# Reordering of the expert fills and gate pieces with new hidden-buffer slots, and the clearing of the block-diagonal operands moved out of setup into the first ramp step

A Trainium2 kernel in raw Bass, reviewed for correctness before it was run.

## The reference

~~~python
import numpy as np
import jax
import jax.numpy as jnp
def _softmax(x, axis=-1):
    return jax.nn.softmax(x, axis=axis)
def _gelu(x):
    return jax.nn.gelu(x, approximate=True)
def _silu(x):
    return jax.nn.silu(x)
def _sigmoid(x):
    return jax.nn.sigmoid(x)
def _layernorm(x, axis=-1, eps=1e-05):
    m = jnp.mean(x, axis=axis, keepdims=True)
    v = jnp.var(x, axis=axis, keepdims=True)
    return (x - m) / jnp.sqrt(v + eps)
def _scatter_add(tgt, idx, src, axis=0):
    return tgt.at[idx].add(src)
def _segment_sum(src, seg, n):
    return jax.ops.segment_sum(src, seg, n)
kernel_name = 'mk_flamingo_gated_d1_seqx_r8_996d9e'
def setup_inputs(seed: int=0):
    np.random.seed(seed)
    _w = jnp.asarray
    def _rec_inputs():
        import jax
        import jax.numpy as jnp
        _rk = jax.random.key(seed)
        x = 7.22e-05 + 1 * jax.random.normal(jax.random.fold_in(_rk, 1), (64, 128, 128), jnp.float32)
        _lenS = 128 - jax.random.randint(jax.random.fold_in(_rk, 7), (64,), 0, max(1, 128 // 4) + 1, jnp.int32)
        _lenS2 = 120 - jax.random.randint(jax.random.fold_in(_rk, 8), (64,), 0, max(1, 120 // 4) + 1, jnp.int32)
        _ctx_768P = jax.random.normal(jax.random.fold_in(_rk, 11), (64, 16, 96), jnp.float32)
        _ctx_768c = jax.random.dirichlet(jax.random.fold_in(_rk, 511), 0.3 * jnp.ones((16,), jnp.float32), (64, 120))
        _ctx_768t = jnp.einsum('bsk,bkd->bsd', _ctx_768c, _ctx_768P)
        _ctx_768t = _ctx_768t * jax.lax.rsqrt(jnp.mean(jnp.square(_ctx_768t)) + 1e-12) * 0.953939
        ctx_768 = -0.000191848 + 0.999787 * (_ctx_768t + 0.3 * jax.random.normal(jax.random.fold_in(_rk, 611), (64, 120, 96), jnp.float32))
        _g = jax.random.normal(jax.random.fold_in(_rk, 9001), (2, 1), jnp.float32)
        _g = jnp.sign(_g) * jnp.maximum(jnp.abs(_g), 1.0) + (_g == 0) * 1.0
        g_xattn = _g[0]
        g_ffn = _g[1]
        return (x, ctx_768, g_xattn, g_ffn)
    x, ctx_768, g_xattn, g_ffn = _rec_inputs()
    def _L0_xattn_setup():
        import math
        import jax, jax.numpy as jnp
        import numpy as np
        B, SQ, SKV = (4, 256, 256)
        D_EMBED, D_CROSS, D_ATT, N_HEADS = (128, 96, 128, 16)
        D_HEAD = D_ATT // N_HEADS
        def _split_heads(t):
            b, s, _ = t.shape
            return t.reshape(b, s, N_HEADS, D_HEAD).transpose(0, 2, 1, 3)
        key = jax.random.key(seed)
        ks = jax.random.split(key, 10)
        s_e = 1.0 / math.sqrt(D_EMBED)
        s_c = 1.0 / math.sqrt(D_CROSS)
        s_a = 1.0 / math.sqrt(D_ATT)
        return {'x': jax.random.normal(ks[0], (B, SQ, D_EMBED), jnp.float32), 'y': jax.random.normal(ks[1], (B, SKV, D_CROSS), jnp.float32), 'Wq': jax.random.normal(ks[2], (D_EMBED, D_ATT), jnp.float32) * s_e, 'bq': jax.random.normal(ks[3], (D_ATT,), jnp.float32) * 0.01, 'Wk': jax.random.normal(ks[4], (D_CROSS, D_ATT), jnp.float32) * s_c, 'bk': jax.random.normal(ks[5], (D_ATT,), jnp.float32) * 0.01, 'Wv': jax.random.normal(ks[6], (D_CROSS, D_ATT), jnp.float32) * s_c, 'bv': jax.random.normal(ks[7], (D_ATT,), jnp.float32) * 0.01, 'Wo': jax.random.normal(ks[8], (D_ATT, D_EMBED), jnp.float32) * s_a, 'bo': jax.random.normal(ks[9], (D_EMBED,), jnp.float32) * 0.01}
    _L0_xattn_all = _L0_xattn_setup()
    _L0_xattn_in = {k: v for k, v in _L0_xattn_all.items() if k in ('Wq', 'bq', 'Wk', 'bk', 'Wv', 'bv', 'Wo', 'bo')}
    del _L0_xattn_all
    def _L0_ffn_setup():
        import jax, jax.numpy as jnp
        import numpy as np
        DIM = 128
        HEADS = 16
        HD = DIM // HEADS
        M = 32
        E = 4
        K = 2
        HID = 256
        MID = 256
        LB = 0.01
        EPS = 1.1920929e-07
        def _rms(x, w):
            return x * jax.lax.rsqrt(jnp.mean(x * x, axis=-1, keepdims=True) + EPS) * w
        def _gelu(x):
            return jax.nn.gelu(x, approximate=False)
        key = jax.random.key(seed)
        ks = jax.random.split(key, 20)
        d = DIM
        w = lambda k, s: jax.random.normal(k, s, jnp.float32) * 0.02
        return {'x': jax.random.normal(ks[0], (4, 128, d), jnp.float32), 'n1_w': jnp.ones((d,), jnp.float32), 'n2_w': jnp.ones((d,), jnp.float32), 'wq': w(ks[1], (d, d)), 'wk': w(ks[2], (d, d)), 'wv': w(ks[3], (d, d)), 'wo': w(ks[4], (d, d)), 'qn_w': jnp.ones((HD,), jnp.float32), 'kn_w': jnp.ones((HD,), jnp.float32), 'gate_w': w(ks[5], (E, d)), 'e0_up': w(ks[6], (HID, d)), 'e0_down': w(ks[7], (d, HID)), 'e1_w1': w(ks[8], (HID, d)), 'e1_w2': w(ks[9], (HID, d)), 'e1_down': w(ks[10], (d, HID)), 'e2_l1': w(ks[11], (MID, d)), 'e2_l2': w(ks[12], (HID, MID)), 'e2_l3': w(ks[13], (MID, HID)), 'e2_l4': w(ks[14], (d, MID)), 'e3_down': w(ks[15], (d, d)), 'e3_up': w(ks[16], (HID, d)), 'e3_out': w(ks[17], (d, HID))}
    _L0_ffn_all = _L0_ffn_setup()
    _L0_ffn_in = {k: v for k, v in _L0_ffn_all.items() if k in ('n1_w', 'n2_w', 'wq', 'wk', 'wv', 'wo', 'qn_w', 'kn_w', 'gate_w', 'e0_up', 'e0_down', 'e1_w1', 'e1_w2', 'e1_down', 'e2_l1', 'e2_l2', 'e2_l3', 'e2_l4', 'e3_down', 'e3_up', 'e3_out')}
    del _L0_ffn_all
    return {'x': x, 'ctx_768': ctx_768, 'g_xattn': g_xattn, 'g_ffn': g_ffn, 'L0_xattn_Wq': _L0_xattn_in['Wq'], 'L0_xattn_bq': _L0_xattn_in['bq'], 'L0_xattn_Wk': _L0_xattn_in['Wk'], 'L0_xattn_bk': _L0_xattn_in['bk'], 'L0_xattn_Wv': _L0_xattn_in['Wv'], 'L0_xattn_bv': _L0_xattn_in['bv'], 'L0_xattn_Wo': _L0_xattn_in['Wo'], 'L0_xattn_bo': _L0_xattn_in['bo'], 'L0_ffn_n1_w': _L0_ffn_in['n1_w'], 'L0_ffn_n2_w': _L0_ffn_in['n2_w'], 'L0_ffn_wq': _L0_ffn_in['wq'], 'L0_ffn_wk': _L0_ffn_in['wk'], 'L0_ffn_wv': _L0_ffn_in['wv'], 'L0_ffn_wo': _L0_ffn_in['wo'], 'L0_ffn_qn_w': _L0_ffn_in['qn_w'], 'L0_ffn_kn_w': _L0_ffn_in['kn_w'], 'L0_ffn_gate_w': _L0_ffn_in['gate_w'], 'L0_ffn_e0_up': _L0_ffn_in['e0_up'], 'L0_ffn_e0_down': _L0_ffn_in['e0_down'], 'L0_ffn_e1_w1': _L0_ffn_in['e1_w1'], 'L0_ffn_e1_w2': _L0_ffn_in['e1_w2'], 'L0_ffn_e1_down': _L0_ffn_in['e1_down'], 'L0_ffn_e2_l1': _L0_ffn_in['e2_l1'], 'L0_ffn_e2_l2': _L0_ffn_in['e2_l2'], 'L0_ffn_e2_l3': _L0_ffn_in['e2_l3'], 'L0_ffn_e2_l4': _L0_ffn_in['e2_l4'], 'L0_ffn_e3_down': _L0_ffn_in['e3_down'], 'L0_ffn_e3_up': _L0_ffn_in['e3_up'], 'L0_ffn_e3_out': _L0_ffn_in['e3_out']}
def reference(x, ctx_768, g_xattn, g_ffn, L0_xattn_Wq, L0_xattn_bq, L0_xattn_Wk, L0_xattn_bk, L0_xattn_Wv, L0_xattn_bv, L0_xattn_Wo, L0_xattn_bo, L0_ffn_n1_w, L0_ffn_n2_w, L0_ffn_wq, L0_ffn_wk, L0_ffn_wv, L0_ffn_wo, L0_ffn_qn_w, L0_ffn_kn_w, L0_ffn_gate_w, L0_ffn_e0_up, L0_ffn_e0_down, L0_ffn_e1_w1, L0_ffn_e1_w2, L0_ffn_e1_down, L0_ffn_e2_l1, L0_ffn_e2_l2, L0_ffn_e2_l3, L0_ffn_e2_l4, L0_ffn_e3_down, L0_ffn_e3_up, L0_ffn_e3_out):
    import jax
    import jax.numpy as jnp
    def _L0_xattn_ref(x, y, Wq, bq, Wk, bk, Wv, bv, Wo, bo):
        import math
        import jax, jax.numpy as jnp
        import numpy as np
        B, SQ, SKV = (4, 256, 256)
        D_EMBED, D_CROSS, D_ATT, N_HEADS = (128, 96, 128, 16)
        D_HEAD = D_ATT // N_HEADS
        def _split_heads(t):
            b, s, _ = t.shape
            return t.reshape(b, s, N_HEADS, D_HEAD).transpose(0, 2, 1, 3)
        q = _split_heads(x @ Wq + bq)
        k = _split_heads(y @ Wk + bk)
        v = _split_heads(y @ Wv + bv)
        scale = 1.0 / math.sqrt(D_HEAD)
        scores = jnp.einsum('bhqd,bhkd->bhqk', q, k) * scale
        weights = jax.nn.softmax(scores, axis=-1)
        out = jnp.einsum('bhqk,bhkd->bhqd', weights, v)
        out = out.transpose(0, 2, 1, 3).reshape(x.shape[0], x.shape[1], D_ATT)
        return out @ Wo + bo
    def _L0_ffn_ref(x, n1_w, n2_w, wq, wk, wv, wo, qn_w, kn_w, gate_w, e0_up, e0_down, e1_w1, e1_w2, e1_down, e2_l1, e2_l2, e2_l3, e2_l4, e3_down, e3_up, e3_out):
        import jax, jax.numpy as jnp
        import numpy as np
        DIM = 128
        HEADS = 16
        HD = DIM // HEADS
        M = 32
        E = 4
        K = 2
        HID = 256
        MID = 256
        LB = 0.01
        EPS = 1.1920929e-07
        def _rms(x, w):
            return x * jax.lax.rsqrt(jnp.mean(x * x, axis=-1, keepdims=True) + EPS) * w
        def _gelu(x):
            return jax.nn.gelu(x, approximate=False)
        B, T, C = x.shape
        h = _rms(x, n1_w)
        heads = lambda w_: (h @ w_.T).reshape(B, T, HEADS, HD).transpose(0, 2, 1, 3)
        q = _rms(heads(wq), qn_w)
        k = _rms(heads(wk), kn_w)
        v = heads(wv)
        scores = jnp.einsum('bhqd,bhkd->bhqk', q, k) * HD ** (-0.5)
        causal = jnp.tril(jnp.ones((T, T), bool))
        scores = jnp.where(causal[None, None], scores, -jnp.inf)
        attn = jax.nn.softmax(scores, axis=-1)
        ao = jnp.einsum('bhqk,bhkd->bhqd', attn, v).transpose(0, 2, 1, 3).reshape(B, T, C) @ wo.T
        ao = ao.at[:, :, :M].set(0.0)
        x = x + ao
        xf = _rms(x, n2_w).reshape(-1, C)
        N = xf.shape[0]
        logits = jnp.nan_to_num(xf @ gate_w.T)
        probs = jax.nn.softmax(logits, axis=-1)
        topv, topi = jax.lax.top_k(probs, K)
        topv = topv / (topv.sum(-1, keepdims=True) + 1e-08)
        wts = jnp.zeros((N, E), x.dtype).at[jnp.arange(N)[:, None], topi].add(topv)
        o0 = _gelu(xf @ e0_up.T) @ e0_down.T
        o1 = jax.nn.silu(xf @ e1_w1.T) * (xf @ e1_w2.T) @ e1_down.T
        o2 = _gelu(_gelu(_gelu(xf @ e2_l1.T) @ e2_l2.T) @ e2_l3.T) @ e2_l4.T
        o3 = _gelu(_gelu(xf @ e3_down.T) @ e3_up.T) @ e3_out.T
        moe = wts[:, 0:1] * o0 + wts[:, 1:2] * o1 + wts[:, 2:3] * o2 + wts[:, 3:4] * o3
        moe = moe.reshape(B, T, C).at[:, :, :M].set(0.0)
        return x + moe
    x = x + jnp.tanh(g_xattn[0]) * _L0_xattn_ref(_layernorm(x, axis=-1), ctx_768, L0_xattn_Wq, L0_xattn_bq, L0_xattn_Wk, L0_xattn_bk, L0_xattn_Wv, L0_xattn_bv, L0_xattn_Wo, L0_xattn_bo)
    x = x + jnp.tanh(g_ffn[0]) * _L0_ffn_ref(_layernorm(x, axis=-1), L0_ffn_n1_w, L0_ffn_n2_w, L0_ffn_wq, L0_ffn_wk, L0_ffn_wv, L0_ffn_wo, L0_ffn_qn_w, L0_ffn_kn_w, L0_ffn_gate_w, L0_ffn_e0_up, L0_ffn_e0_down, L0_ffn_e1_w1, L0_ffn_e1_w2, L0_ffn_e1_down, L0_ffn_e2_l1, L0_ffn_e2_l2, L0_ffn_e2_l3, L0_ffn_e2_l4, L0_ffn_e3_down, L0_ffn_e3_up, L0_ffn_e3_out)
    return x
_drawn_inputs = setup_inputs
def setup_inputs(seed=0):
    import zlib
    import numpy as np
    out = dict(_drawn_inputs(seed))
    spreads = {'L0_ffn_n1_w': (1.0, 0.2),
     'L0_ffn_n2_w': (1.0, 0.6),
     'L0_ffn_qn_w': (1.0, 0.6),
     'L0_ffn_kn_w': (1.0, 0.6)}
    factors = {'L0_xattn_bq': 8.0,
     'L0_xattn_bk': 64.0,
     'L0_xattn_bv': 6.3,
     'L0_xattn_bo': 6.232,
     'L0_ffn_e1_w1': 4.113,
     'L0_ffn_e1_w2': 4.036,
     'L0_ffn_e1_down': 4.044,
     'L0_ffn_e2_l1': 8.0,
     'L0_ffn_e2_l2': 8.0,
     'L0_ffn_e2_l3': 8.0,
     'L0_ffn_e2_l4': 8.0,
     'L0_ffn_e3_down': 8.0,
     'L0_ffn_e3_up': 8.0,
     'L0_ffn_e3_out': 8.0,
     'L0_ffn_e0_up': 8.0,
     'L0_ffn_e0_down': 8.0}
    for name, (base, spread) in spreads.items():
        noise = np.random.default_rng([zlib.crc32(name.encode()), seed]).standard_normal(out[name].shape)
        drawn = base * np.exp(spread * noise) if base else spread * noise
        out[name] = jnp.asarray(drawn.astype(out[name].dtype))
    for name, factor in factors.items():
        out[name] = (out[name] * factor).astype(out[name].dtype)
    return out
~~~

## The kernel before

This version passed the check below.

Parts that the change does not touch are left out, as marked.

~~~python
from contextlib import ExitStack
import numpy as np
import concourse.bass as bass
from concourse import mybir
F32 = mybir.dt.float32
BF16 = mybir.dt.bfloat16
F32R = mybir.dt.float32r
ALU = mybir.AluOpType
ACT = mybir.ActivationFunctionType
AX = mybir.AxisListType
P = 128
SEQS = 64
KV = 120
DC = 96
H = 16
HD = 8
E = 4
HID = 256
KEEP = 32
UP = P - KEEP
G = 4
NG = SEQS // G
TOK = G * P
CT = G * KV
HT = 4
NT = H // HT
VW = HD + 1
SPLIT = 3
HIGH_LOW = {"q": (0, 1, 0), "k": (0, 0, 1)}
LN_EPS = 1e-5
RMS_EPS = 1.1920929e-07
SCALE = float(HD) ** -0.5
MASKED = -1e30
F32_MAX = float(np.finfo(np.float32).max)
WCOLS = [("Wq", P), ("Wk", P), ("Wv", P), ("Wo", P), ("wqk", 2 * P), ("wv", P), ("wo", UP), ("gate", P),
         ("e0_up", HID), ("e1_w1", HID), ("e1_w2", HID), ("e2_l1", HID), ("e2_l2", 2 * HID), ("e2_l3", 2 * HID),
         ("e3_down", P), ("e3_up", HID),
         ("down0", 2 * UP), ("down1", 2 * UP), ("down2", 2 * UP), ("down3", 2 * UP)]
VCOLS = ["bv", "bq", "bk", "n1", "n2", "qn", "kn", "gx", "gf"]
ROWS = ["bo"]
M_FILLS = [("e1_w1", 0), ("e1_w2", 0), ("e1_w1", 1), ("e1_w2", 1), ("e2_l1", 0), ("e2_l1", 1), ("e0_up", 0), ("e0_up", 1),
           ("down", 1), ("e2_l2", 0), ("e2_l2", 1), ("down", 0), ("e3_down", 0), ("e2_l3", 0), ("e2_l3", 1),
           ("e3_up", 0), ("e3_up", 1)]
LATE_FILLS = [("down", 2), ("down", 3)]
HID_AT = {"e1": 0, "e2_l1": 2, "e0_up": 4, "e2_l2": 0, "e3_down": 4, "e2_l3": 6, "e3_up": 8}
DOWN_OF = {0: "e0_up", 1: "e1", 2: "e2_l3", 3: "e3_up"}
RINGS = {"s1": ["s1a", "s1b"], "s2": ["s2a", "s2b"], "x": ["xa", "xb"],
         "x4": ["xa", "xb", "t", "pv"],
         "pvA": ["pv"], "n": ["s1b", "s1a"], "pvB": ["s1a", "pv"], "tA": ["t"], "tB": ["t", "s1b"]}
BANKS = ["s1a", "s1b", "s2a", "s2b", "xa", "xb", "pv", "t"]
S1B_EARLY = 10
def first_scores():
    a, b = ([(p, "s1", (b, c), "s1") for b in range(G) for c in range(NT)] for p in "AB")
    fills = [("M", "fill", f, "x4") for f in M_FILLS]
    between = {
        0: [("M", "squares", 0, None), ("L", "fill", LATE_FILLS[0], "x4")],
        1: [("B", "v", 0, "x4"), ("B", "qT", 0, "x4")],
        2: [("B", "kT", 0, "x4"), ("M", "norm", 0, None), ("L", "fill", LATE_FILLS[1], "x4")],
        3: [("M", "xfT", 0, "x4")],
        4: [("B", "norm", 0, None), ("M", "logits", 0, "x4"), fills.pop(0), fills.pop(0)],
        5: [("L", "store", 0, None), fills.pop(0), fills.pop(0), ("M", "gates", 0, None)],
        6: [fills.pop(0)],
        7: [fills.pop(0), ("M", "gates", 1, None)],
        8: [("M", "gates", 2, None)],
        9: [fills.pop(0), ("M", "gates", 3, None)],
        10: [fills.pop(0), ("M", "gates", 4, None), ("M", "copy", 0, None), ("B", "copy", 0, None)],
        11: [fills.pop(0), ("A", "base", 0, None)],
    }
    for i in range(12, len(a)):
        between[i] = [fills.pop(0)]
    s = []
    for i, tile in enumerate(a):
        s += [tile] + between[i]
    s += [("A", "mT", 0, "x4"), ("N", "load", 0, None)]
    left = S1B_EARLY
    for i, fill in enumerate(fills):
        n = left // (len(fills) - i)
        s += [fill] + b[S1B_EARLY - left:S1B_EARLY - left + n]
        left -= n
    return s
def second_scores():
    tiles = [(p, b, c) for p in "AB" for b in range(G) for c in range(NT)]
    left = [("B", "s1", (b, c), "s1") for b in range(G) for c in range(NT)][S1B_EARLY:]
    later = {i: [tile] for i, tile in enumerate(left)}
    later[len(left)] = [("B", "mT", 0, "x")]
    later[5].append(("N", "stats", 0, None))
    later[9] = [("N", "norm", 0, None)]
    later[12] = [("N", "xT", 0, "n")]
    later[14] = [("N", "q", 0, "n")]
    later[16] = [("N", "k", 0, "n")]
    later[17] = [("N", "stacks", 0, None)]
    for i, (p, b, c) in enumerate(tiles):
        later.setdefault(i + 2, []).append((p, "pv", (b, c), "pv" + p if c == NT - 1 else None))
        if c == NT - 1:
            later.setdefault(i + 4, []).append((p, "oT", b, "t" + p))
# ... lines 96 to 98 left out
    n = G * NT + 5
    later[n + 1].append(("A", "stats", 0, None))
    later[n + 4].append(("A", "norm", 0, None))
    later[n + 6].append(("A", "hT", 0, "x"))
    for b in range(G):
        later[n + 7 + b].append(("A", "qk", b, "x"))
    later[n + 10].append(("A", "squares", 0, None))
    later.setdefault(n + 14, []).append(("N", "v", 0, "x"))
    later.setdefault(n + 15, []).append(("A", "sums", 0, None))
    s = []
    for i in range(len(tiles) + 6):
        if i < len(tiles):
            p, b, c = tiles[i]
            s.append((p, "s2", (b, c), "s2"))
        s += later.get(i, [])
    return s + [("B", "out", 0, None), ("A", "scale", 0, None)]
def schedule_of_a_step():
    return first_scores() + second_scores()
SCHEDULE = schedule_of_a_step()
def bank_of_each_use():
    at, out = dict.fromkeys(RINGS, 0), {}
    for part, work, index, ring in SCHEDULE:
        if ring:
            out[part, work, index] = RINGS[ring][at[ring] % len(RINGS[ring])]
            at[ring] += 1
    return out
BANK = bank_of_each_use()
def uses_before(parts, key=None):
    n = dict.fromkeys(BANKS, 0)
    for part, work, index, ring in SCHEDULE:
        if (part, work, index) == key:
            break
        if ring and part in parts:
            n[BANK[part, work, index]] += 1
    return n
PARTS = "NABML"
RAMP = [(-1, "N"), (0, "NA"), (1, "NAB"), (2, "NABM")]
LOOP = (3, NG - 1)
TAIL = [(NG - 1, "ABML"), (NG, "BML"), (NG + 1, "ML"), (NG + 2, "L")]
class Step:
    def __init__(self, t, parts):
        self.t, self.parts = t, parts
        self.works = [(p, w, i) for p, w, i, _ in SCHEDULE if p in parts]
        self.before = {k: uses_before(parts, k)[BANK[k]] for k in self.works if k in BANK}
        full = uses_before(PARTS)
        self.base = dict.fromkeys(BANKS, 0)
        for t0, p in RAMP + TAIL:
            if parts == PARTS or t0 >= t:
                continue
            for b, n in uses_before(p).items():
                self.base[b] += n
        if parts == PARTS:
            ramp = {b: sum(uses_before(p)[b] for _, p in RAMP) for b in BANKS}
            self.base = {b: t * full[b] + (ramp[b] - LOOP[0] * full[b]) for b in BANKS}
        elif t >= LOOP[1]:
            for b in BANKS:
                self.base[b] += (LOOP[1] - LOOP[0]) * full[b]
    def group(self, part):
        return self.t + 1 - PARTS.index(part)
    def first(self, part):
        return self.parts != PARTS and self.group(part) == 0
    def fills(self, *key):
        return self.base[BANK[key]] + self.before[key] + 1
    def drains(self, sources, fill=None):
        uses = {}
        for key in sources:
            uses[BANK[key]] = max(uses.get(BANK[key], 0), self.before[key] + 1)
        if fill is not None:
            uses[BANK[fill]] = max(uses.get(BANK[fill], 0), self.before[fill])
        pairs = [(bank, self.base[bank] + n) for bank, n in uses.items()]
        return [(bank, n) for bank, n in pairs if not isinstance(n, int) or n > 0]
def run_steps(engine, step):
    for t, parts in RAMP:
        step(Step(t, parts))
    with engine.Fori(*LOOP) as t:
        step(Step(t, PARTS))
    for t, parts in TAIL:
        step(Step(t, parts))
def build(nc, x, ctxT, weights, vcols, rows, out):
    ctx = ExitStack()
    with ctx:
        def sb(name, shape, dt=F32):
            return ctx.enter_context(nc.sbuf_tensor(name, shape, dt))
        def sem(name):
            return ctx.enter_context(nc.semaphore(name))
        psum = {b: ctx.enter_context(nc.psum_tensor(f"ps_{b}", [P, 512], F32)) for b in BANKS}
        filled = {b: sem(f"filled_{b}") for b in BANKS}
        drained = {b: sem(f"drained_{b}") for b in BANKS}
        W = sb("W", [P, sum(n for _, n in WCOLS)])
        at, w = 0, {}
        for name, n in WCOLS:
            w[name] = W[:, at:at + n]
            at += n
        vc = sb("vc", [P, len(VCOLS)])
        col = {n: vc[:, i:i + 1] for i, n in enumerate(VCOLS)}
        rw = sb("rw", [P, len(ROWS) * P])
        bo = rw[:]
        tg = sb("tg", [P, 2])
# ... lines 197 to 214 left out
        scratch = {p + o: nc.dram_tensor(f"scratch_{p}{o}", [P * SPLIT, TOK], F32, kind="Internal").ap() for p in "AB" for o in "qk"}
        qTb = {p: sb("qTb" + p, [P, TOK], BF16) for p in "AB"}
        kTb = {p: sb("kTb" + p, [P, G * keys[p]], BF16) for p in "AB"}
        qd = {p: sb("qd" + p, [P, HT, NT, TOK], F32R) for p in "AB"}
        kst = {p: sb("kst" + p, [P, NT, G * keys[p]], F32R) for p in "AB"}
        kd = {p: sb("kd" + p, [P, H, G * keys[p]], BF16) for p in "AB"}
        V = {p: sb("V" + p, [P, G, H, VW]) for p in "AB"}
        mpad = {p: sb("mpad" + p, [P, P]) for p in "AB"}
# ... lines 223 to 231 left out
        probs = hid[:, 0:4]
        th, tu = hid[:, 5], hid[:, 4]
        oT = hid[:, 4]
        stA, stB = sb("stA", [P, G, 6]), sb("stB", [P, G, 6])
        mvA, mvB = sb("mvA", [P, G, 2]), sb("mvB", [P, G, 2])
        veA, veB = sb("veA", [P, G]), sb("veB", [P, G])
        rsA = sb("rsA", [P, G])
        rB = sb("rB", [P, 6, G])
        hs, hr = sb("hs", [P, 2 * H * G]), sb("hr", [P, 2 * H * G])
        ssM, msM, rM = sb("ssM", [P, G]), sb("msM", [P, G]), sb("rM", [P, G])
        lg = sb("lg", [P, 8, G, E])
        sm = sb("sm", [P, 5, G])
        cmp = sb("cmp", [P, 2, G, E, E])
        gates = sb("gates", [P, G, E])
        const_loaded = sem("const_loaded")
        setup_pe, bias_ready = sem("setup_pe"), sem("bias_ready")
        setup_dve, setup_pool, setup_act = sem("setup_dve"), sem("setup_pool"), sem("setup_act")
        setup_pool_chain = sem("setup_pool_chain")
        x_loaded, ctx_loaded, stored = sem("x_loaded"), sem("ctx_loaded"), sem("stored")
        kd_loaded = {p: sem("kd_loaded" + p) for p in "AB"}
        stacks_loaded = {p: sem("stacks_loaded" + p) for p in "AB"}
        m_loaded = {p: sem("m_loaded" + p) for p in "AB"}
        cast_ready = {p: sem("cast_ready" + p) for p in "AB"}
        high_ready = {o: sem("high_ready_" + o) for o in "qk"}
        split_stored = {o: sem("split_stored_" + o) for o in "qk"}
        a_stats, a_rstd, xn_ready, x1_base = (sem(n) for n in ("a_stats", "a_rstd", "xn_ready", "x1_base"))
        x1_copied, b_stats, b_pow, b_rs, hb_ready = (sem(n) for n in ("x1_copied", "b_stats", "b_pow", "b_rs", "hb_ready"))
        x2_ready, sq_ready, hs_ready, root_ready, hr_ready, qk_ready = (sem(n) for n in ("x2_ready", "sq_ready", "hs_ready", "root_ready", "hr_ready", "qk_ready"))
        y_ready = sem("y_ready")
        m_sq, m_ms, m_r, xf_ready, y_copied = (sem(n) for n in ("m_sq", "m_ms", "m_r", "xf_ready", "y_copied"))
        gate_step, gate_exp, silu_tanh = (sem(n) for n in ("gate_step", "gate_exp", "silu_tanh"))
        rden_ready = {p: sem("rden_ready" + p) for p in "AB"}
        GROUP_KD, GROUP_STACKS, GROUP_M, USE_STORED = 16 * H, 16 * 2 * HT, 16 * HT, 16 * SPLIT
        def uses_of_split(st, part):
            g = st.group(part)
            if part == "N":
                return 0 if st.first("N") else 2 * g - 1
            return min(2 * g + 2, 2 * NG - 1) if isinstance(g, int) else 2 * g + 2
        SETUP_DVE, SETUP_POOL, SETUP_ACT = 1, 1, 1
        GATE_STEPS = 16
        block = ctx.enter_context(nc.Block())
        @block.sync
        def _(sp):
            sp.dma_start(W[:], weights).then_inc(const_loaded, 16)
            sp.dma_start(vc[:], vcols).then_inc(const_loaded, 16)
            sp.dma_start(rw[:], rows).then_inc(const_loaded, 16)
            def store_split(st, part, to, o):
                key = (part, {"N": o, "B": o + "T"}[part], 0)
                sp.wait_ge(drained[BANK[key]], st.fills(*key))
                width = G * keys[to] if o == "k" else TOK
                rows3 = scratch[to + o].rearrange("(p s) t -> p s t", s=SPLIT)
                for s in range(SPLIT):
                    sp.dma_start(rows3[:, s, 0:width], split[o][:, HIGH_LOW[o][s], 0:width].bitcast(F32)).then_inc(split_stored[o], 16)
            def load_stacks(st, part, to):
                n = uses_of_split(st, part)
                sp.wait_ge(split_stored["q"], n * USE_STORED + USE_STORED)
                sp.wait_ge(split_stored["k"], n * USE_STORED + USE_STORED)
                rows = HD * SPLIT
                for j in range(HT):
                    at = slice(32 * j, 32 * j + rows)
                    q, k = (scratch[to + o].rearrange("(c j r) t -> j r c t", j=HT, r=rows)[j] for o in "qk")
                    sp.dma_start(qd[to][at, j, :, :].bitcast(F32), q).then_inc(stacks_loaded[to], 16)
                    sp.dma_start(kst[to][at, :, :].bitcast(F32), k[:, :, 0:G * keys[to]]).then_inc(stacks_loaded[to], 16)
            def load_block_diagonal_keys(st, part, to):
                sp.wait_ge(cast_ready[to], st.group(part) * 2 + 2)
                for h in range(H):
                    r = slice(h * HD, h * HD + HD)
                    sp.dma_start(kd[to][r, h, :], kTb[to][r, :]).then_inc(kd_loaded[to], 16)
            def step(st):
                for part, work, index in st.works:
                    g = st.group(part)
                    if (part, work) == ("N", "load"):
                        if not st.first("N"):
                            sp.wait_ge(xn_ready, g)
                            sp.wait_ge(x1_base, g)
                        sp.dma_start(xt[:], x[bass.ds(g * G, G), :, :].rearrange("b t d -> t b d")).then_inc(x_loaded, 16)
                        sp.dma_start(ctT[:], ctxT[:, bass.ds(g * CT, CT)]).then_inc(ctx_loaded, 16)
                    elif (part, work) == ("N", "k"):
                        load_block_diagonal_keys(st, "N", "A")
                        store_split(st, "N", "A", "q")
                        store_split(st, "N", "A", "k")
                        if st.parts == "N":
                            load_stacks(st, "N", "A")
                    elif (part, work) == ("N", "stacks") and st.parts != "N":
                        sp.wait_ge(filled[BANK["A", "s2", (G - 1, NT - 1)]], st.fills("A", "s2", (G - 1, NT - 1)))
                        load_stacks(st, "N", "A")
                    elif (part, work) == ("B", "kT"):
                        load_block_diagonal_keys(st, "B", "B")
                        store_split(st, "B", "B", "q")
                        store_split(st, "B", "B", "k")
                        load_stacks(st, "B", "B")
                    elif work == "mT":
                        sp.wait_ge(drained[BANK[part, "mT", 0]], st.fills(part, "mT", 0))
                        for j in range(HT):
                            row = 32 * j + HD * SPLIT
                            sp.dma_start(qd[part][row:row + 1, j, :, :].rearrange("p c (b q) -> p (c b) q", b=G).bitcast(F32),
                                         mTr[part][j * NT * G:(j + 1) * NT * G, :].bitcast(F32)).then_inc(m_loaded[part], 16)
            sp.wait_ge(setup_pool, SETUP_POOL)
            sp.wait_ge(setup_dve, SETUP_DVE)
            run_steps(sp, step)
        @block.gpsimd
        def _(pool):
            chain = [0]
            def link(ins):
                chain[0] += 1
                ins.then_inc(setup_pool_chain, 1)
                pool.wait_ge(setup_pool_chain, chain[0])
            pool.memset(kd["B"][:], 0.0)
            pool.memset(qd["B"][:].bitcast(F32), 0.0)
            pool.memset(kst["B"][:].bitcast(F32), 1.0)
            link(pool.memset(identf[:], 0.0))
            link(pool.affine_select(out=identf[:], in_=identf[:], compare_op=ALU.not_equal, fill=1.0, base=0,
                                    pattern=[[-1, P]], channel_multiplier=1))
            link(pool.tensor_copy(identb[:], identf[:]))
            link(pool.memset(above[:], 0.0))
            link(pool.affine_select(out=above[:], in_=above[:], compare_op=ALU.is_ge, fill=MASKED, base=0,
                                    pattern=[[0, 1], [-1, P]], channel_multiplier=1))
            link(pool.memset(neg_half[:], -0.5))
            link(pool.memset(rms_eps[:], RMS_EPS))
            link(pool.memset(one[:], 1.0))
            link(pool.memset(lower[:], 0.0))
            for e in range(E):
                if e:
                    link(pool.memset(lower[:, e * E:e * E + e], 1.0))
            pool.wait_ge(setup_act, SETUP_ACT)
            pool.memset(V["A"][:, :, :, HD:VW], 1.0)
            link(pool.memset(V["B"][:, :, :, HD:VW], 1.0))
            pool.memset(rB[:], 0.0).then_inc(setup_pool, 1)
            pool.wait_ge(setup_pool, 1)
            pool.wait_ge(bias_ready, 2)
            ones = one[:].rearrange("p (a b) -> p a b", a=1).to_broadcast([P, G, P])
            def step(st):
                for part, work, index in st.works:
                    g = st.group(part)
                    if (part, work) == ("N", "norm"):
                        pool.wait_ge(a_stats, g * 3 + 3)
                        pool.tensor_tensor(rsA[:], veA[:], neg_half[:], ALU.pow).then_inc(a_rstd, 1)
                    elif (part, work) == ("M", "squares"):
                        pool.wait_ge(y_ready, g + 1)
                        pool.tensor_tensor(sqM, x2[:], x2[:], ALU.mult).then_inc(m_sq, 1)
                    elif (part, work) == ("M", "copy"):
                        if not st.first("M"):
                            pool.wait_ge(stored, g * 16)
                        pool.tensor_tensor(ym[:], xy[:], ones, ALU.mult).then_inc(y_copied, 1)
                    elif (part, work) == ("M", "norm"):
                        pool.wait_ge(m_ms, g * 2 + 2)
                        pool.tensor_tensor(rM[:], msM[:], neg_half[:], ALU.pow).then_inc(m_r, 1)
                    elif (part, work) == ("B", "copy"):
                        pool.wait_ge(b_stats, g * 3 + 3)
                        if not st.first("B"):
                            pool.wait_ge(y_copied, g)
                        pool.tensor_tensor(xy[:], x1[:], ones, ALU.mult).then_inc(x1_copied, 1)
                    elif (part, work) == ("A", "stats"):
# ... lines 385 to 395 left out
                        pool.tensor_tensor(rB[:, 5], rB[:, 4], rB[:, 0], ALU.mult).then_inc(b_rs, 1)
                    elif (part, work) == ("A", "base"):
                        if not st.first("A"):
                            pool.wait_ge(x2_ready, g)
                            pool.wait_ge(x1_copied, g)
# ... lines 401 to 409 left out
        def _(act):
            act.wait_ge(const_loaded, 48)
            nc.scalar.activation(tg[:], vc[:, len(VCOLS) - 2:len(VCOLS)], ACT.Tanh).then_inc(setup_act, 1)
            act.wait_ge(setup_dve, SETUP_DVE)
            def queries_or_keys(st, part, to, o, **affine):
                key = (part, {"N": o, "B": o + "T"}[part], 0)
# ... lines 416 to 423 left out
            def step(st):
                for part, work, index in st.works:
# ... lines 426 to 465 left out
                    elif (part, work) == ("B", "kT"):
                        queries_or_keys(st, "B", "B", "k", scale=col["kn"])
                    elif (part, work, index) == ("M", "gates", 0):
                        act.wait_ge(gate_step, g * GATE_STEPS + 3)
                        nc.scalar.activation(lg[:, 3], lg[:, 2], ACT.Exp).then_inc(gate_exp, 1)
# ... lines 471 to 473 left out
                    elif work == "fill" and index[0] == "e1_w1":
# ... lines 475 to 478 left out
                        nc.scalar.activation(th, bank[:], ACT.Tanh, scale=0.5).then_inc(silu_tanh, 1)
                    elif work == "fill" and index[0] in HID_AT:
                        if index == ("e0_up", 0):
                            for b, n in st.drains([("M", "fill", ("e1_w1", 1)), ("M", "fill", ("e1_w2", 1))]):
                                act.wait_ge(drained[b], n)
                        act.wait_ge(full, st.fills(*key))
                        nc.scalar.activation(hid[:, HID_AT[index[0]] + index[1], :], bank[:], ACT.Gelu).then_inc(done, 1)
                    elif work == "s2":
                        k = keys[part]
# ... lines 488 to 499 left out
        def _(dve):
            def statistics(src, stats_of, mv, ve, stats, g):
# ... lines 502 to 509 left out
                dve.wait_ge(stats, g * 3 + 2)
                nc.vector.tensor_scalar(ve[:], mv[:, :, 1], LN_EPS, None, ALU.add).then_inc(stats, 1)
            def low_part(st, part, to, o, affine, scalar):
                key = (part, {"N": o, "B": o + "T"}[part], 0)
# ... lines 514 to 517 left out
                    .then_inc(drained[BANK[key]], 1)
            def step(st):
                for part, work, index in st.works:
                    key, g = (part, work, index), st.group(part)
                    if key in BANK:
                        bank, full, done = psum[BANK[key]], filled[BANK[key]], drained[BANK[key]]
                    if (part, work) == ("N", "stats"):
                        dve.wait_ge(x_loaded, g * 16 + 16)
                        statistics(xt, stA, mvA, veA, a_stats, g)
                    elif (part, work) == ("N", "norm"):
                        dve.wait_ge(a_rstd, g + 1)
                        for b in range(G):
                            ins = nc.vector.tensor_scalar(xn[:, b, :], xt[:, b, :], mvA[:, b, 0:1], rsA[:, b:b + 1],
                                                          ALU.subtract, ALU.mult)
                        ins.then_inc(xn_ready, 1)
                    elif (part, work) == ("A", "stats"):
                        for b, n in st.drains([("A", "wo", b) for b in range(G)]):
                            dve.wait_ge(drained[b], n)
                        statistics(x1, stB, mvB, veB, b_stats, g)
                    elif (part, work) == ("A", "norm"):
                        dve.wait_ge(b_rs, g + 1)
                        for b in range(G):
                            ins = nc.vector.tensor_scalar(hb[:, b, :], x1[:, b, :], mvB[:, b, 0:1], rB[:, 5, b:b + 1],
                                                          ALU.subtract, ALU.mult)
                        ins.then_inc(hb_ready, 1)
                    elif (part, work) == ("B", "norm"):
                        if not st.first("B"):
                            dve.wait_ge(xf_ready, g)
                        for b in range(G):
                            ins = nc.vector.tensor_scalar(x2[:, b, :], x1[:, b, :], mvB[:, b, 0:1], rB[:, 0, b:b + 1],
                                                          ALU.subtract, ALU.mult)
# ... lines 549 to 572 left out
                    elif (part, work) == ("M", "logits"):
# ... lines 574 to 576 left out
                        nc.vector.tensor_scalar(lg[:, 1], logits, 0.0, -F32_MAX, ALU.min, ALU.max).then_inc(done, 1)
                    elif (part, work) == ("M", "gates"):
                        choose_experts(st, g, index)
                    elif work == "s1":
# ... lines 581 to 586 left out
                    elif work == "fill" and index[0] == "e1_w2":
# ... lines 588 to 596 left out
                        dve.wait_ge(full, st.fills(*key))
                        nc.vector.scalar_tensor_tensor(out=hid[:, HID_AT["e1"] + c, :], in0=tu, scalar=0.5, in1=bank[:],
                                                       op0=ALU.mult, op1=ALU.mult).then_inc(done, 1)
                    elif work == "fill" and index[0] == "down":
                        e = index[1]
                        order = [f for f in M_FILLS if f[0] == "down"] + LATE_FILLS
                        n = order.index(index)
                        if n == 0:
# ... lines 605 to 609 left out
                        for b in range(G):
                            ins = nc.vector.scalar_tensor_tensor(
                                out=ym[:, b, KEEP:P], in0=bank[:, b * UP:(b + 1) * UP], scalar=gates[:, b, e:e + 1],
                                in1=ym[:, b, KEEP:P], op0=ALU.mult, op1=ALU.add)
                        ins.then_inc(done, 1)
# ... lines 615 to 638 left out
            def choose_experts(st, g, piece):
# ... lines 640 to 665 left out
                    link(nc.vector.tensor_tensor(cmp[:, 1].rearrange("p b e j -> p b (e j)"), cmp[:, 1].rearrange("p b e j -> p b (e j)"),
                                                 lower[:].rearrange("p (a n) -> p a n", a=1).to_broadcast([P, G, E * E]), ALU.mult))
                elif piece == 3:
                    link(nc.vector.tensor_tensor(cmp[:, 0].rearrange("p b e j -> p (b e j)"), cmp[:, 0].rearrange("p b e j -> p (b e j)"),
                                                 cmp[:, 1].rearrange("p b e j -> p (b e j)"), ALU.add))
                    link(nc.vector.tensor_reduce(lg[:, 6], cmp[:, 0], AX.X, ALU.add))
                    link(nc.vector.tensor_scalar(lg[:, 7], lg[:, 6], 1.5, None, ALU.is_lt))
                    link(nc.vector.tensor_tensor(lg[:, 6], lg[:, 5], lg[:, 7], ALU.mult))
                else:
                    link(nc.vector.tensor_reduce(sm[:, 3], lg[:, 6], AX.X, ALU.add))
                    link(nc.vector.tensor_scalar(sm[:, 1], sm[:, 3], 1e-8, None, ALU.add))
                    link(nc.vector.reciprocal(sm[:, 2], sm[:, 1]))
                    link(nc.vector.scalar_tensor_tensor(out=gates[:], in0=lg[:, 6], scalar=gf, in1=over_experts(sm[:, 2]),
                                                        op0=ALU.mult, op1=ALU.mult))
                    assert n[0] == GATE_STEPS
            nc.vector.memset(kd["A"][:], 0.0)
            nc.vector.memset(qd["A"][:].bitcast(F32), 0.0)
            nc.vector.memset(kst["A"][:].bitcast(F32), 1.0)
            for p in "AB":
                nc.vector.memset(mpad[p][:], 0.0)
            nc.vector.memset(psum["pv"][:], 0.0)
            dve.wait_ge(const_loaded, 48)
            dve.wait_ge(setup_act, SETUP_ACT)
            dve.wait_ge(setup_pool, SETUP_POOL)
            dve.wait_ge(setup_pe, 1)
            nc.vector.tensor_tensor(gxbo[:], psum["t"][:, 0:P], bo, ALU.add).then_inc(bias_ready, 1)
            dve.wait_ge(bias_ready, 1)
            nc.vector.tensor_scalar(gxbo[:], gxbo[:], gx, None, ALU.mult).then_inc(bias_ready, 1)
            nc.vector.tensor_scalar(qns[:], col["qn"], SCALE, None, ALU.mult).then_inc(setup_dve, 1)
            dve.wait_ge(setup_dve, 1)
            run_steps(dve, step)
        @block.tensor
        def _(pe):
            mm = nc.tensor.matmul
            pe.wait_ge(const_loaded, 48)
            mm(psum["t"][:, 0:P], col["bv"].to_broadcast([P, P]), w["Wo"], start=True, stop=True).then_inc(setup_pe, 1)
            pe.wait_ge(setup_dve, SETUP_DVE)
            def transposes(st, key, of, n, sources=()):
                for b, v in st.drains(sources, key):
# ... lines 705 to 708 left out
            def step(st):
                for part, work, index in st.works:
# ... lines 711 to 754 left out
                    elif (part, work) in (("B", "qT"), ("B", "kT")):
                        pe.wait_ge(qk_ready, g + 1)
                        first = 0 if work == "qT" else P
                        transposes(st, key, lambda b: qk[:, b, first:first + P], G)
                    elif work == "s1":
                        b, c = index
# ... lines 761 to 766 left out
                        o = bank[:, 0:HT * k].rearrange("p (h k) -> p h k", h=HT)
                        ins = mm(o, qTb[part][:, b * P:(b + 1) * P], kd[part][:, c * HT:(c + 1) * HT, b * k:(b + 1) * k],
                                 start=True, stop=part == "A")
                        if part == "B":
# ... lines 771 to 776 left out
                    elif work == "s2":
# ... lines 778 to 784 left out
                        o = bank[0:k, :].rearrange("p (h q) -> p h q", h=HT)
                        ins = mm(o, kst[part][:, c, b * k:(b + 1) * k], qd[part][:, :, c, b * P:(b + 1) * P],
                                 start=True, stop=part == "A")
                        if part == "B":
# ... lines 789 to 791 left out
                    elif work == "pv":
# ... lines 793 to 795 left out
                        sources = [(part, "s2", index)] + ([("B", "v", 0)] if part == "B" and index == (0, 0) else [])
                        for bk, v in st.drains(sources, last if c == 0 else None):
                            pe.wait_ge(drained[bk], v)
                        for j in range(HT):
# ... lines 800 to 807 left out
                    elif work == "wo":
# ... lines 809 to 811 left out
                        mm(bank[:, 0:n], onT[:], w["Wo"] if part == "A" else w["wo"], start=True, stop=True).then_inc(done, 1)
                    elif work == "fill" and index[0] == "down":
                        h = DOWN_OF[index[1]]
                        sources = [(part, "fill", ("e1_w2" if h == "e1" else h, k)) for k in range(2) if part == "M"]
                        for b, v in st.drains(sources, key):
                            pe.wait_ge(drained[b], v)
                        for b in range(G):
                            for k in range(2):
                                ins = mm(bank[:, b * UP:(b + 1) * UP], hid[:, HID_AT[h] + k, b * P:(b + 1) * P],
                                         w[f"down{index[1]}"][:, k * UP:(k + 1) * UP], start=k == 0, stop=k == 1)
                        ins.then_inc(done, 1)
                    elif work == "fill" and index[0] in ("e2_l2", "e2_l3", "e3_up"):
                        name, c = index
                        h = {"e2_l2": "e2_l1", "e2_l3": "e2_l2", "e3_up": "e3_down"}[name]
                        chunks = range(1 if name == "e3_up" else 2)
                        for b, v in st.drains([("M", "fill", (h, k)) for k in chunks], key):
                            pe.wait_ge(drained[b], v)
                        for k in chunks:
                            ins = mm(bank[:], w[name][:, k * HID + c * P:k * HID + (c + 1) * P], hid[:, HID_AT[h] + k, :],
                                     start=k == 0, stop=k == chunks[-1])
                        ins.then_inc(done, 1)
# ... lines 833 to 838 left out
def kernel(**inputs):
# ... lines 840 to 849 left out
    def chunks(m):
        return _np.concatenate([m[:P], m[P:]], axis=1)
    parts = {"Wq": a["Wq"], "Wk": wide(a["Wk"]), "Wv": wide(a["Wv"]), "Wo": a["Wo"],
             "wqk": _np.concatenate([f["wq"].T, f["wk"].T], axis=1), "wv": f["wv"].T, "wo": f["wo"].T[:, KEEP:],
             "gate": wide(f["gate_w"]).T, "e0_up": f["e0_up"].T, "e1_w1": f["e1_w1"].T, "e1_w2": f["e1_w2"].T,
# ... lines 855 to 858 left out
    cols = {"bv": a["bv"], "bq": a["bq"], "bk": a["bk"], "n1": f["n1_w"], "n2": f["n2_w"], "qn": _np.tile(f["qn_w"], H),
            "kn": _np.tile(f["kn_w"], H), "gx": _np.repeat(i["g_xattn"], P), "gf": _np.repeat(i["g_ffn"], P)}
# ... lines 861 to 868 left out
    args = [nc.dram_tensor(f"in_{n}", v.shape, mybir.dt.from_np(v.dtype), kind="ExternalInput").ap() for n, v in arrays.items()]
    o = nc.dram_tensor("out_x", (SEQS, P, P), F32, kind="ExternalOutput").ap()
# ... lines 871 to 874 left out
~~~

## The change

The change shortens the start of the kernel. The small constants load first, the sync engine issues the first input load without waiting for setup, and the clears of `kd`, `qd` and `kst` run beside the first N step, guarded by `a_cleared` and `b_cleared`. It also spreads the gate pieces over more score tiles and moves the two gated `down` fills later, so that some dependent expert layers, such as `e3_down` and `e3_up`, have more distance between them. `HID_AT` is reassigned so that every hidden activation stays in place until its later reader has run.

~~~diff
--- before.py
+++ after.py
@@ -38,12 +38,12 @@
          ("down0", 2 * UP), ("down1", 2 * UP), ("down2", 2 * UP), ("down3", 2 * UP)]
 VCOLS = ["bv", "bq", "bk", "n1", "n2", "qn", "kn", "gx", "gf"]
 ROWS = ["bo"]
 M_FILLS = [("e1_w1", 0), ("e1_w2", 0), ("e1_w1", 1), ("e1_w2", 1), ("e2_l1", 0), ("e2_l1", 1), ("e0_up", 0), ("e0_up", 1),
-           ("down", 1), ("e2_l2", 0), ("e2_l2", 1), ("down", 0), ("e3_down", 0), ("e2_l3", 0), ("e2_l3", 1),
+           ("e2_l2", 0), ("e2_l2", 1), ("e3_down", 0), ("down", 1), ("e2_l3", 0), ("e2_l3", 1), ("down", 0),
            ("e3_up", 0), ("e3_up", 1)]
 LATE_FILLS = [("down", 2), ("down", 3)]
-HID_AT = {"e1": 0, "e2_l1": 2, "e0_up": 4, "e2_l2": 0, "e3_down": 4, "e2_l3": 6, "e3_up": 8}
+HID_AT = {"e1": 0, "e2_l1": 2, "e0_up": 4, "e2_l2": 8, "e3_down": 2, "e2_l3": 6, "e3_up": 8}
 DOWN_OF = {0: "e0_up", 1: "e1", 2: "e2_l3", 3: "e3_up"}
 RINGS = {"s1": ["s1a", "s1b"], "s2": ["s2a", "s2b"], "x": ["xa", "xb"],
          "x4": ["xa", "xb", "t", "pv"],
          "pvA": ["pv"], "n": ["s1b", "s1a"], "pvB": ["s1a", "pv"], "tA": ["t"], "tB": ["t", "s1b"]}
@@ -59,15 +59,17 @@
         3: [("M", "xfT", 0, "x4")],
         4: [("B", "norm", 0, None), ("M", "logits", 0, "x4"), fills.pop(0), fills.pop(0)],
         5: [("L", "store", 0, None), fills.pop(0), fills.pop(0), ("M", "gates", 0, None)],
         6: [fills.pop(0)],
-        7: [fills.pop(0), ("M", "gates", 1, None)],
-        8: [("M", "gates", 2, None)],
-        9: [fills.pop(0), ("M", "gates", 3, None)],
-        10: [fills.pop(0), ("M", "gates", 4, None), ("M", "copy", 0, None), ("B", "copy", 0, None)],
-        11: [fills.pop(0), ("A", "base", 0, None)],
+        7: [fills.pop(0)],
+        8: [("M", "gates", 1, None), fills.pop(0)],
+        9: [fills.pop(0)],
+        10: [("M", "gates", 2, None), fills.pop(0), ("M", "copy", 0, None), ("B", "copy", 0, None)],
+        11: [fills.pop(0)],
+        12: [("M", "gates", 3, None), fills.pop(0), ("A", "base", 0, None)],
+        13: [("M", "gates", 4, None), fills.pop(0)],
     }
-    for i in range(12, len(a)):
+    for i in range(14, len(a)):
         between[i] = [fills.pop(0)]
     s = []
     for i, tile in enumerate(a):
         s += [tile] + between[i]
@@ -243,8 +245,9 @@
         sm = sb("sm", [P, 5, G])
         cmp = sb("cmp", [P, 2, G, E, E])
         gates = sb("gates", [P, G, E])
         const_loaded = sem("const_loaded")
+        a_cleared, b_cleared = sem("a_cleared"), sem("b_cleared")
         setup_pe, bias_ready = sem("setup_pe"), sem("bias_ready")
         setup_dve, setup_pool, setup_act = sem("setup_dve"), sem("setup_pool"), sem("setup_act")
         setup_pool_chain = sem("setup_pool_chain")
         x_loaded, ctx_loaded, stored = sem("x_loaded"), sem("ctx_loaded"), sem("stored")
@@ -271,11 +274,11 @@
         GATE_STEPS = 16
         block = ctx.enter_context(nc.Block())
         @block.sync
         def _(sp):
-            sp.dma_start(W[:], weights).then_inc(const_loaded, 16)
             sp.dma_start(vc[:], vcols).then_inc(const_loaded, 16)
             sp.dma_start(rw[:], rows).then_inc(const_loaded, 16)
+            sp.dma_start(W[:], weights).then_inc(const_loaded, 16)
             def store_split(st, part, to, o):
                 key = (part, {"N": o, "B": o + "T"}[part], 0)
                 sp.wait_ge(drained[BANK[key]], st.fills(*key))
                 width = G * keys[to] if o == "k" else TOK
@@ -306,8 +309,10 @@
                             sp.wait_ge(x1_base, g)
                         sp.dma_start(xt[:], x[bass.ds(g * G, G), :, :].rearrange("b t d -> t b d")).then_inc(x_loaded, 16)
                         sp.dma_start(ctT[:], ctxT[:, bass.ds(g * CT, CT)]).then_inc(ctx_loaded, 16)
                     elif (part, work) == ("N", "k"):
+                        if st.parts == "N":
+                            sp.wait_ge(a_cleared, 1)
                         load_block_diagonal_keys(st, "N", "A")
                         store_split(st, "N", "A", "q")
                         store_split(st, "N", "A", "k")
                         if st.parts == "N":
@@ -315,8 +320,10 @@
                     elif (part, work) == ("N", "stacks") and st.parts != "N":
                         sp.wait_ge(filled[BANK["A", "s2", (G - 1, NT - 1)]], st.fills("A", "s2", (G - 1, NT - 1)))
                         load_stacks(st, "N", "A")
                     elif (part, work) == ("B", "kT"):
+                        if st.first("B"):
+                            sp.wait_ge(b_cleared, 1)
                         load_block_diagonal_keys(st, "B", "B")
                         store_split(st, "B", "B", "q")
                         store_split(st, "B", "B", "k")
                         load_stacks(st, "B", "B")
@@ -325,21 +332,16 @@
                         for j in range(HT):
                             row = 32 * j + HD * SPLIT
                             sp.dma_start(qd[part][row:row + 1, j, :, :].rearrange("p c (b q) -> p (c b) q", b=G).bitcast(F32),
                                          mTr[part][j * NT * G:(j + 1) * NT * G, :].bitcast(F32)).then_inc(m_loaded[part], 16)
-            sp.wait_ge(setup_pool, SETUP_POOL)
-            sp.wait_ge(setup_dve, SETUP_DVE)
             run_steps(sp, step)
         @block.gpsimd
         def _(pool):
             chain = [0]
             def link(ins):
                 chain[0] += 1
                 ins.then_inc(setup_pool_chain, 1)
                 pool.wait_ge(setup_pool_chain, chain[0])
-            pool.memset(kd["B"][:], 0.0)
-            pool.memset(qd["B"][:].bitcast(F32), 0.0)
-            pool.memset(kst["B"][:].bitcast(F32), 1.0)
             link(pool.memset(identf[:], 0.0))
             link(pool.affine_select(out=identf[:], in_=identf[:], compare_op=ALU.not_equal, fill=1.0, base=0,
                                     pattern=[[-1, P]], channel_multiplier=1))
             link(pool.tensor_copy(identb[:], identf[:]))
@@ -365,8 +367,12 @@
                     g = st.group(part)
                     if (part, work) == ("N", "norm"):
                         pool.wait_ge(a_stats, g * 3 + 3)
                         pool.tensor_tensor(rsA[:], veA[:], neg_half[:], ALU.pow).then_inc(a_rstd, 1)
+                        if st.parts == "N":
+                            pool.memset(kd["B"][:], 0.0)
+                            pool.memset(qd["B"][:].bitcast(F32), 0.0)
+                            pool.memset(kst["B"][:].bitcast(F32), 1.0).then_inc(b_cleared, 1)
                     elif (part, work) == ("M", "squares"):
                         pool.wait_ge(y_ready, g + 1)
                         pool.tensor_tensor(sqM, x2[:], x2[:], ALU.mult).then_inc(m_sq, 1)
                     elif (part, work) == ("M", "copy"):
@@ -529,8 +535,12 @@
                         for b in range(G):
                             ins = nc.vector.tensor_scalar(xn[:, b, :], xt[:, b, :], mvA[:, b, 0:1], rsA[:, b:b + 1],
                                                           ALU.subtract, ALU.mult)
                         ins.then_inc(xn_ready, 1)
+                        if st.parts == "N":
+                            nc.vector.memset(kd["A"][:], 0.0)
+                            nc.vector.memset(qd["A"][:].bitcast(F32), 0.0)
+                            nc.vector.memset(kst["A"][:].bitcast(F32), 1.0).then_inc(a_cleared, 1)
                     elif (part, work) == ("A", "stats"):
                         for b, n in st.drains([("A", "wo", b) for b in range(G)]):
                             dve.wait_ge(drained[b], n)
                         statistics(x1, stB, mvB, veB, b_stats, g)
@@ -677,11 +687,8 @@
                     link(nc.vector.reciprocal(sm[:, 2], sm[:, 1]))
                     link(nc.vector.scalar_tensor_tensor(out=gates[:], in0=lg[:, 6], scalar=gf, in1=over_experts(sm[:, 2]),
                                                         op0=ALU.mult, op1=ALU.mult))
                     assert n[0] == GATE_STEPS
-            nc.vector.memset(kd["A"][:], 0.0)
-            nc.vector.memset(qd["A"][:].bitcast(F32), 0.0)
-            nc.vector.memset(kst["A"][:].bitcast(F32), 1.0)
             for p in "AB":
                 nc.vector.memset(mpad[p][:], 0.0)
             nc.vector.memset(psum["pv"][:], 0.0)
             dve.wait_ge(const_loaded, 48)
~~~

## The check

The check is the build for the chip, then a run in the instruction-level simulator with its race detector on. The run must end, and the outputs must be finite and agree with the reference within bounds. The ways it can end:

A. it passes
B. a data race: two accesses to the same memory (SBUF, PSUM or DRAM) that nothing orders, a PSUM bank conflict among them
C. a semaphore race: a wait that different increments can meet, or an increment or clear that is not ordered with a wait and can change what the wait sees
D. deadlock or hang: instructions wait on each other for ever, whether the build finds the cycle, the simulator stops, or the run times out
E. NaN or inf turns up in an output or on the way
F. wrong values: finite, but they differ from the reference by more than the check allows
G. a read of memory that was never written or still holds another tile's data, or an access out of bounds
H. the build refuses the kernel: no space, an operand or instruction that the hardware rules do not allow, or a check of the builder such as low-precision accumulation
I. the chip stops the program with an error

## The review, before the run

**Hidden slots.** The new M order is e1 (fills 0-3), e2_l1 (4, 5), e0_up (6, 7), e2_l2 (8, 9), e3_down (10), down 1 (11), e2_l3 (12, 13), down 0 (14), e3_up (15, 16).
- Slots 0, 1 (e1) are read by down 1. e2_l2 no longer overwrites them.
- Slots 2, 3 (e2_l1) are read by both e2_l2 fills. e3_down then takes slot 2. ScalarE writes it after `act.wait_ge(full, ...)` on a fill that TensorE issues after those reads.
- Slots 4, 5 (e0_up) live until down 0 at fill 14. e3_down no longer touches slot 4.
- Slots 8, 9 hold the previous group's e3_up until L's down 3 in `between[2]`. e2_l2 comes at tile 10 and e3_up only after e2_l3. Matmul order plus the `full` wait covers both reuses.
- `probs` (0-3) and `oT` (4) are rewritten only in the second half. Their fills follow every M fill on TensorE.
- - Among the M fills, `tu`/`th` (4, 5) are last read by down 0, before the next group's e1 fills.

**Fill counts.** `between` pops 12 fills through tile 13 and one each at 14 and 15, leaving three. The early B tiles split 3, 3, 4, which sums to `S1B_EARLY` = 10. Banks and counts come from `SCHEDULE`, so `fills` and `drains` follow the new order. All engines walk one order, and no visible wait points forward.

**Gates.** Piece 4 precedes down 1 in `between[13]`. `("M", "copy")` at tile 10 also precedes it. The pieces keep their order, so `g * GATE_STEPS + 3` and the total of 16 hold. L's last use of the old `gates` is at tile 2. `down` order is still 1, 0, 2, 3, so `n == 0` still names down 1. `("A", "base")` still follows `("B", "copy")` on the Pool queue.

**Setup.** All three constant loads still total 48, and the engines wait for 48, so their order is free. Without its setup waits, SP first writes `xt` and `ctT`, which no setup instruction shown touches. PE and ACT still wait on `setup_dve`, and Pool on `bias_ready`.

**Clears, A.** VectorE clears in step -1. The increment sits on the last of three memsets. SP waits `a_cleared` before the first `kd["A"]` DMA, and the stack and mT DMAs come later on SP. PE sees the zeros through the load semaphores.

**Clears, B.** Pool clears once, in the only step with `st.parts == "N"`. `st.first("B")` is true at t = 1, group 0, before SP's first B DMA. No A work touches B's buffers. The clear needs nothing that waits for it, so no cycle forms.

**Least trusted place.** This is the last two tail steps, "ML" then "L". x4 use 7 + k maps fill k to a bank, so down 0 moves from `t` (k = 11) to `xb` (k = 14). Before, e3_up 0 reused `t`, so TensorE waited for down 0's drain, and VectorE's next accumulation into `ym` inherited that order. Now nothing in "ML" reuses `xb`, and both L fills use `xa`.

In "L" alone, down 2 reads the `ym` that down 0 wrote, on the same engine. The order must therefore come from the omitted waits in the `down` branch or in the TensorE prologue. The visible TensorE branch has no sources for L. In the old order it therefore could not by itself have protected e2_l3 1 (`xb`) or e3_up (`t`, `pv`) in that step. Since that version passed, an omitted wait for the final step must exist, and one over the base counts of these banks also covers down 0. In the earlier steps the second-half work reuses these banks, which supplies the order.

**Numerics.** Weights, formulas and accumulation order are unchanged. Row padding is still cleared to 0 in `qd` and 1 in `kst`.

Chances: A 80%, B 10%, C 2%, D 2%, E 1%, F 3%, G 1%, H 1%, I 0%.

Forecast: A

## The result

The version failed with a data race.

~~~text
RaceCondition: Single-core race (core 0)
READ(ym) without proper synchronization with prior op WRITE(ym) which is DVE instruction #2302, but this READ is only synchronized with DVE instructions through #2301.
Prior Instruction I-3310 : DVE TensorScalarPtr wait:S[filled_t]>=192 out=[dt.float32@ym_set+32:[[512, 128], [1, 96]]] in=[dt.float32@ps_t_set:[[512, 128], [1, 96]], dt.float32@gates_set:[[16, 128], [1, 1]], dt.float32@ym_set+32:[[512, 128], [1, 96]]] op0=AluOpType.mult reverse0=False op1=AluOpType.add reverse1=False apply_transpose=False is_tensor_scalar_addr=False is_scalar_tensor_tensor=True is_tensor_tensor_scan=False negate_second_output=False 
Current Instruction I-3315 : DVE TensorScalarPtr wait:S[filled_xa]>=303 out=[dt.float32@ym_set+32:[[512, 128], [1, 96]]] in=[dt.float32@ps_xa_set:[[512, 128], [1, 96]], dt.float32@gates_set+2:[[16, 128], [1, 1]], dt.float32@ym_set+32:[[512, 128], [1, 96]]] op0=AluOpType.mult reverse0=False op1=AluOpType.add reverse1=False apply_transpose=False is_tensor_scalar_addr=False is_scalar_tensor_tensor=True is_tensor_tensor_scan=False negate_second_output=False 
~~~

## The repair

A later version passed the same check. Against the failing version:

~~~diff
--- before.py
+++ after.py
@@ -601,18 +601,21 @@
                             for b, n in st.drains([("M", "fill", ("e1_w2", c - 1))]):
                                 dve.wait_ge(drained[b], n)
                         dve.wait_ge(silu_tanh, g * 2 + c + 1)
                         nc.vector.scalar_tensor_tensor(out=tu, in0=th, scalar=1.0, in1=psum[u][:],
                                                        op0=ALU.add, op1=ALU.mult).then_inc(drained[u], 1)
                         dve.wait_ge(drained[u], st.fills("M", "fill", ("e1_w1", c)))
                         dve.wait_ge(full, st.fills(*key))
                         nc.vector.scalar_tensor_tensor(out=hid[:, HID_AT["e1"] + c, :], in0=tu, scalar=0.5, in1=bank[:],
                                                        op0=ALU.mult, op1=ALU.mult).then_inc(done, 1)
+                    elif work == "fill" and index == M_FILLS[-1]:
+                        for b, n in st.drains([("M", "fill", [f for f in M_FILLS if f[0] == "down"][-1])]):
+                            dve.wait_ge(drained[b], n)
                     elif work == "fill" and index[0] == "down":
                         e = index[1]
                         order = [f for f in M_FILLS if f[0] == "down"] + LATE_FILLS
                         n = order.index(index)
                         if n == 0:
                             dve.wait_ge(y_copied, g + 1)
                         elif index != LATE_FILLS[0]:
                             for b, v in st.drains([(part, "fill", order[n - 1])]):
                                 dve.wait_ge(drained[b], v)
~~~

## Why

**The fault.** `ym` is accumulated by VectorE, one expert after another. For `("down", 2)`, which is `LATE_FILLS[0]`, the `down` branch takes no wait on the previous expert. The context of the repair shows this: `elif index != LATE_FILLS[0]:` guards the wait on `order[n - 1]`. So the order from down 0 to down 2 had to come from elsewhere, through TensorE's reuse of down 0's bank.

**The banks.** The `x4` ring is `["xa", "xb", "t", "pv"]`. The seven uses before the first M fill are down 2, v, qT, kT, down 3, xfT and logits, numbers 0 to 6. Fill k is then use 7+k, until `s += [("A", "mT", 0, "x4"), ...]` takes a use. After that, fill k is use 8+k.

- Before: 13 fills precede mT. Down 0 is fill 11, use 18, bank `t`. `("e2_l3", 1)` is fill 14, use 22, again `t`. TensorE therefore waited for down 0's drain of `t` before that fill. Later it filled `xa` for down 2, and VectorE waited on `filled_xa`. The chain VectorE, TensorE, VectorE put down 0 before down 2.
- After: 14 fills precede mT, which is use 21. Down 0 is fill 14, use 22, bank `t`. The two e3_up fills take `pv` and `xa`. Their waits name `e3_down` and the earlier uses of `pv` and `xa` (`e2_l3` 0 and 1), all drained by ScalarE. Neither of them waits for down 0's drain.

In steps that hold A or B work, an `oT` transpose refills `t` later in the step and restores the chain. In the tail, "ML" has no such work, and "L" follows with both fills on `xa`. There, in the code shown, down 2's matmul waits only for the last drain of `xa`, that of `("e3_up", 1)`.

**The message.** The earlier write reads `ps_t` with `gates` offset 0, so it is down 0, b = 0. The later access reads `ps_xa` with offset 2, so it is down 2, b = 0. Uses of `t` per group are six from `x4` (2, 6, 10, 14, 18, 22), four from `tA` and two from `tB`. That is 12, and 12 × 16 groups = 192. So `S[filled_t]>=192` is the last fill of `t` in the program, in the last group. VectorE was synchronised only through #2301, the instruction just before down 0's first.

**The repair.** At `index == M_FILLS[-1]`, that is `("e3_up", 1)`, VectorE now waits on `st.drains` of the last M `down`, namely `drained[t]` at down 0's count. VectorE's own increment meets this wait, so it adds no cycle. Down 2 comes later in VectorE's stream and is now ordered after all of down 0. This is a real completion wait, so it cures the race.

Placing the wait in the M step fits `Step`. `before` holds only the works of that step's parts, so the "L" step has no entry for an M key.

The three added lines are the whole repair. The moved clears, the constant load order, the gate spread and the new hidden slots stayed as they were in a version that passed. They have nothing to do with this failure.

**Not settled.** The count 303 on `filled_xa` cannot be derived in full, because some schedule lines that may use the `x` ring are left out.

## On a chip

The skill page "VectorE: DVE Perf Modes" says that program order does not make a same-engine read after write safe without a semaphore, so the order was not guaranteed. The same page reports that one intervening VectorE operation removed the stale reads it measured, and here the writes for the other three b stand between each write of `ym[:, b]` and its read, so harm looks unlikely. No chip run is shown.

## The review in hindsight

The review named the right place, the step from "ML" to "L" with down 0 and down 2 on `ym`, but gave B only 10%.

The step that went wrong is "x4 use 7 + k maps fill k to a bank". It assumed that no other `x4` use falls between the fills. The line `s += [("A", "mT", 0, "x4"), ...]` puts one there, so the later fills shift by one. Down 0 is on `t`, not `xb`, and before the change `("e2_l3", 1)` was the fill that reused `t`, not e3_up 0.

That slip supported the next one: "Since that version passed, an omitted wait for the final step must exist". With the right map, `("e3_up", 1)` sits on `xa`. `st.drains(sources, key)` for down 2 then already waits for ScalarE's last drain in "ML", which covers the e2_l3 and e3_up activations. The visible code explains why the earlier version passed, through bank reuse alone. The new order removes that reuse for down 0, so nothing visible orders it before down 2. The guard `elif index != LATE_FILLS[0]:` was among the lines left out, so the review could suspect the missing wait but not confirm it.

Its findings on hidden slots, gates and clears stand: the repaired version kept them and passed.

## What to carry to other kernels

When a schedule is reordered and banks are dealt from a ring, recount every ring use, including those of other parts between the moved items. Look for orderings that came only from one engine waiting to reuse a bank. Check the tail steps separately, since the work that restores such an ordering in the loop may be absent there. A passing earlier version does not prove that an explicit wait exists, and an accumulation on one VectorE queue needs a semaphore path or an explicit drain between each write and the next read.
